# A change to a kernel

A Trainium2 kernel in Tile. Each change is traced through the code before it is run; then its result is given, and at the end why.

## The inputs

From the reference program:

~~~python
kernel_name = 'mk_conv_preact_d2_conv_nchw128_261b6a'
~~~

The reference program's inputs, by name, type and shape:

~~~text
x: float32 [8, 128, 128, 128]
L0_conv_temp_f: float32 [8, 1, 1]
L0_conv_w1: float32 [8, 128, 1, 1]
L0_conv_b1: float32 [8]
L0_conv_bn_gamma: float32 [8]
L0_conv_bn_beta: float32 [8]
L0_conv_bn_mean: float32 [8]
L0_conv_bn_var: float32 [8]
L0_conv_w2: float32 [128, 8, 1, 1]
L0_conv_b2: float32 [128]
L0_conv_projf_w: float32 [128, 256, 1, 1]
L0_conv_temp_s: float32 [8, 1, 1]
L0_conv_q1_w: float32 [128, 128, 1, 1]
L0_conv_q1_b: float32 [128]
L0_conv_k1_w: float32 [128, 128, 1, 1]
L0_conv_k1_b: float32 [128]
L0_conv_v1_w: float32 [128, 128, 1, 1]
L0_conv_v1_b: float32 [128]
L0_conv_q3_w: float32 [64, 2, 3, 3]
L0_conv_q5_w: float32 [64, 2, 5, 5]
L0_conv_k3_w: float32 [64, 2, 3, 3]
L0_conv_k5_w: float32 [64, 2, 5, 5]
L0_conv_v3_w: float32 [64, 2, 3, 3]
L0_conv_v5_w: float32 [64, 2, 5, 5]
L0_conv_c3_w: float32 [64, 2, 3, 3]
L0_conv_c5_w: float32 [64, 2, 5, 5]
L0_conv_projs_w: float32 [128, 256, 1, 1]
L1_conv_W_in: float32 [128, 512]
L1_conv_conv_w: float32 [256, 4]
L1_conv_conv_b: float32 [256]
L1_conv_W_xproj: float32 [256, 40]
L1_conv_W_dt: float32 [8, 256]
L1_conv_b_dt: float32 [256]
L1_conv_A_log: float32 [256, 16]
L1_conv_D_param: float32 [256]
L1_conv_W_out: float32 [256, 128]
~~~

## The kernel

This version passes the check below. Parts that the changes do not touch are left out, as marked.

~~~python
from contextlib import ExitStack
import numpy as np
import concourse.bass as bass
import concourse.tile as tile
from concourse import mybir
from concourse._compat import with_exitstack
F32 = mybir.dt.float32
AF = mybir.ActivationFunctionType
ALU = mybir.AluOpType
AX = mybir.AxisListType
PSUM = bass.MemoryType.PSUM
DRAM = bass.MemoryType.DRAM
B, C, H, W = 8, 128, 128, 128
HW = H * W
NH, HD = 8, 16
NG = C // 2
NK = C // 16
NU = 65
DI, DS, DR = 256, 16, 8
NORM_EPS = 1e-5
L2_EPS = 1e-12
GR = 33
PL = GR * GR
T = 512
_CONSTS = [
# ... lines 26 to 64 left out
_WPACK = ["q", "k", "v", "pf1", "pf2", "ps1", "ps2"]
def _layout(a):
# ... lines 67 to 83 left out
    taps = np.zeros((4, NG, 2, 8, 8, 2, 4, 4), np.float32)
    for n, c in enumerate("qkvc"):
        for y in range(4):
            for x in range(4):
# ... lines 88 to 93 left out
    o["cw"] = a[p + "conv_w"].T.reshape(1, 4 * DI)
    xp = a[p + "W_xproj"].reshape(2, 128, DR + 2 * DS).transpose(1, 0, 2)
    wx = np.zeros((128, 2, 4, 32), np.float32)
    wx[:, :, :2, :DR] = xp[:, :, None, :DR]
# ... lines 98 to 102 left out
    o["same64"] = np.tile(np.eye(64, dtype=np.float32), (2, 1))
    o["gath"] = np.tile(np.eye(32, dtype=np.float32), (4, 1))
    o["wout"] = a[p + "W_out"].reshape(2, 128, C).transpose(1, 0, 2).reshape(128, -1)
    halves = [a[p + n].reshape(2, 128).T for n in ("conv_b", "b_dt", "D_param")]
    o["dvec"] = np.concatenate(halves, 1)
    o["alog"] = a[p + "A_log"].reshape(DI // 32, 32, 4, 4).transpose(2, 1, 3, 0).reshape(128, -1)
    return {n: np.ascontiguousarray(v) for n, v in o.items()}
class InOrder:
    def __init__(self, tc, engine):
        self.tc, self.engine, self.last = tc, engine, None
    def __getattr__(self, name):
        method = getattr(self.engine, name)
        def call(*args, **kwargs):
            made = method(*args, **kwargs)
            if self.last is not None:
                after = mybir.DependencyInfo(mybir.DependencyClass.NoSync, mybir.DependencyReason.DATA)
                self.tc.add_manual_dep(made.ins, self.last, after, reason="in order")
            self.last = made.ins.name
            return made
        return call
@with_exitstack
def tile_kernel(ctx: ExitStack, tc: tile.TileContext, I: dict, out: bass.AP):
    nc = tc.nc
    dram = ctx.enter_context(tc.tile_pool(name="dram", bufs=1, space=DRAM))
    last = ctx.enter_context(tc.tile_pool(name="last", bufs=1))
    layer0 = ctx.enter_context(ExitStack())
    keep = layer0.enter_context(tc.tile_pool(name="keep", bufs=1))
    def scratch(name, shape):
        return dram.tile(shape, F32, name=name)
    XN = scratch("XN", [B, C, HW])
    XR = scratch("XR", [B, C, HW])
    PQKVX = [scratch(f"P{n}", [B, C, 16, PL]) for n in "qkvx"]
    R1 = scratch("R1", [B, NK, HW])
    OFL = scratch("OFL", [B, C, HW])
    VS = scratch("VS", [B, NG, 128, 256])
    LS = scratch("LS", [B, NG, 128, 256])
    X1 = scratch("X1", [B, C, HW])
    cst = keep.tile([128, len(_CONSTS) * 128], F32, name="cst")
    nc.sync.dma_start(cst, I["consts"])
    def const(name, n=1):
        i = _CONSTS.index(name)
        return cst[:, i * 128 : (i + n) * 128]
    eye = const("ident")
    wp = keep.tile([128, len(_WPACK) * 128 + NK], F32, name="wp")
    nc.scalar.dma_start(wp, I["wpack"])
    def weight(name):
        i = _WPACK.index(name)
        return wp[:, i * 128 : (i + 1) * 128]
    w1T = wp[:, len(_WPACK) * 128 :]
    cvec = keep.tile([128, 5], F32, name="cvec")
    nc.scalar.dma_start(cvec, I["cvec"])
    eps = keep.tile([128, 1], F32, name="eps")
    nc.vector.memset(eps, NORM_EPS)
    rF = keep.tile([128, B], F32, name="rF")
    aS = keep.tile([128, B, HD], F32, name="aS")
    aF = keep.tile([128, B, 256], F32, name="aF")
    gn1 = last.tile([128, B, 2], F32, name="gn1")
    def group_norm(pool, psum, stats, scale, shift):
        mv = pool.tile([128, 2], F32, name="gn_mv")
        nc.vector.bn_aggr(mv, stats)
        gm = psum.tile([128, 512], F32, name="gn_gm", tag="ps")
        nc.tensor.matmul(gm[:, 0:1], lhsT=const("group4"), rhs=mv[:, 0:1], start=True, stop=True)
        d = pool.tile([128, 2], F32, name="gn_d")
        nc.vector.tensor_copy(d[:, 0:1], gm[:, 0:1])
        v = pool.tile([128, 1], F32, name="gn_v")
        nc.vector.tensor_tensor(d[:, 1:2], mv[:, 0:1], d[:, 0:1], ALU.subtract)
        nc.vector.scalar_tensor_tensor(v, d[:, 1:2], d[:, 1:2], mv[:, 1:2], ALU.mult, ALU.add)
        gv = psum.tile([128, 512], F32, name="gn_gv", tag="ps")
        nc.tensor.matmul(gv[:, 0:1], lhsT=const("group4"), rhs=v, start=True, stop=True)
        sd = pool.tile([128, 1], F32, name="gn_sd")
        nc.scalar.activation(sd, gv[:, 0:1], AF.Sqrt, bias=eps)
        nc.vector.reciprocal(scale, sd)
        nc.vector.tensor_scalar(shift, d[:, 0:1], scale, -1.0, ALU.mult, ALU.mult)
        return mv
    def attention(pool, psum, gram, r_row, r_col, temp):
        s = pool.tile([128, 128], F32, name="at_s")
        nc.vector.tensor_scalar(s, gram, r_row, None, ALU.mult)
        tp = psum.tile([128, 512], F32, name="at_t", tag="ps")
        nc.tensor.transpose(tp[:, :128], s, eye)
        a = pool.tile([128, 128], F32, name="at_a")
        nc.vector.tensor_scalar(a, tp[:, :128], r_col, temp, ALU.mult, ALU.mult)
        nc.vector.tensor_tensor(a, a, const("mask"), ALU.mult)
        nc.vector.tensor_tensor(a, a, const("neg"), ALU.add)
        mx = pool.tile([128, 1], F32, name="at_m")
        nc.vector.tensor_reduce(mx, a, AX.X, ALU.max, negate=True)
        sm = pool.tile([128, 1], F32, name="at_sum")
        e = pool.tile([128, 128], F32, name="at_e")
        nc.scalar.activation(e, a, AF.Exp, bias=mx, accum_out=sm)
        nc.vector.reciprocal(sm, sm)
        nc.vector.tensor_scalar(e, e, sm, None, ALU.mult)
        return e
    with tc.tile_pool(name="a_x", bufs=4) as xp_, tc.tile_pool(name="a_p", bufs=5) as pp_, tc.tile_pool(
        name="a_t", bufs=2
    ) as tp_, tc.tile_pool(name="a_s", bufs=2) as sp_, tc.tile_pool(name="a_ps", bufs=8, space=PSUM) as psum:
        XQ = HW // 4
        planes = {}
        for b in range(B):
            xts = [xp_.tile([128, XQ], F32, name="xt") for _ in range(4)]
            st = sp_.tile([128, 32, 6], F32, name="st")
            for i in range(4):
                nc.sync.dma_start(xts[i], I["x"][b, :, i * XQ : (i + 1) * XQ])
            for i in range(32):
                nc.vector.bn_stats(st[:, i, :], xts[i // 8][:, i % 8 * 512 : (i % 8 + 1) * 512])
            ss = sp_.tile([128, 2], F32, name="ss")
            mv = group_norm(sp_, psum, st.rearrange("p a b -> p (a b)"), ss[:, 0:1], ss[:, 1:2])
            m = sp_.tile([128, 2], F32, name="m")
            nc.vector.tensor_scalar(m[:, 0:1], mv[:, 0:1], ss[:, 0:1], ss[:, 1:2], ALU.mult, ALU.add)
            nc.vector.tensor_tensor(m[:, 0:1], m[:, 0:1], m[:, 0:1], ALU.mult)
            nc.vector.tensor_scalar(m[:, 1:2], mv[:, 1:2], ss[:, 0:1], ss[:, 0:1], ALU.mult, ALU.mult)
            nc.vector.tensor_tensor(m[:, 0:1], m[:, 0:1], m[:, 1:2], ALU.add)
            nc.scalar.activation(m[:, 1:2], m[:, 0:1], AF.Sqrt)
            nc.vector.tensor_scalar(m[:, 1:2], m[:, 1:2], float(HW), L2_EPS, ALU.mult, ALU.max)
            nc.vector.reciprocal(m[:, 0:1], m[:, 1:2])
            nc.vector.tensor_scalar(rF[:, b : b + 1], m[:, 0:1], 128.0, None, ALU.mult)
            def group(R):
                q = min(R, 31) // 8
                if R == 8 * q:
                    nr = 9 if q == 3 else 8
                    for n in "qkvx":
                        t = planes[n] = pp_.tile([128, 4, 4, 9, GR], F32, name=f"p{n}", tag="planes")
# ... lines 223 to 237 left out
                for n in range(3):
                    ps = psum.tile([128, 4, W], F32, name="a_mm", tag="ps")
                    for y, now in pairs:
                        nc.tensor.matmul(ps[:, y : y + 2], lhsT=weight("qkv"[n]), rhs=now, start=True, stop=True)
                    for e in (0, 2):
# ... lines 243 to 246 left out
                        else:
                            nc.scalar.activation(o, frm, AF.Identity, bias=cvec[:, n : n + 1])
                for y, now in pairs:
                    for e in (0, 2):
# ... lines 251 to 254 left out
                if R in (7, 15, 23, 32):
                    R0, nr = R - r, r + 1
                    for n in range(4):
                        nc.sync.dma_start(
                            PQKVX[n][b, :, :, R0 * GR : (R0 + nr) * GR],
                            ts[n].rearrange("p y x r c -> p (y x) (r c)")[:, :, 0 : nr * GR],
                        )
            px = 1024
            for i in range(HW // px):
                cols = slice(i * px, (i + 1) * px)
                xt = xts[i // 4][:, i % 4 * px : (i % 4 + 1) * px]
                nc.vector.tensor_scalar(xt, xt, ss[:, 0:1], ss[:, 1:2], ALU.mult, ALU.add)
                nc.sync.dma_start(XN[b, :, cols], xt)
                rows = px // W
                n = rows if i else rows - 1
                x0 = XR[b, :, HW - (i * rows + rows - n) * W :]
                if not i:
                    nc.sync.dma_start(XR[b, :, 0:W], xt[:, 0:W])
                nc.sync.dma_start(
                    bass.AP(x0.tensor, x0.offset, [x0.ap[0], [-W, n], [1, W]]),
                    xt[:, (rows - n) * W :].rearrange("p (h w) -> p h w", w=W),
                )
                r1 = tp_.tile([NK, px], F32, name="r1")
                for j in range(px // 512):
                    ps = psum.tile([128, 512], F32, name="a_mr", tag="ps")
                    nc.tensor.matmul(ps[:NK], lhsT=w1T, rhs=xt[:, j * 512 : (j + 1) * 512], start=True, stop=True)
                    nc.scalar.copy(r1[:, j * 512 : (j + 1) * 512], ps[:NK])
                nc.sync.dma_start(R1[b, :, cols], r1)
                group(2 * i)
                group(2 * i + 1)
            group(32)
    with tc.tile_pool(name="b_x", bufs=1) as xp_, tc.tile_pool(name="b_g", bufs=1) as gp_, tc.tile_pool(
        name="b_w", bufs=3
    ) as wk, tc.tile_pool(name="b_s", bufs=2) as sp_, tc.tile_pool(name="b_ps", bufs=8, space=PSUM) as psum:
        xh = xp_.tile([128, C, W], F32, name="xh")
        w2 = gp_.tile([13 * (NK + 1), 13 * C], F32, name="w2")
        nc.sync.dma_start(w2, I["w2blk"])
        bn = gp_.tile([128, 5, NK], F32, name="bn")
        nc.sync.dma_start(bn.rearrange("p a k -> p (a k)"), I["bn"].partition_broadcast(128))
        bs = gp_.tile([128, 2, NK], F32, name="bs")
        nc.scalar.activation(bs[:, 0, :], bn[:, 4, :], AF.Sqrt, bias=eps)
        nc.vector.reciprocal(bs[:, 0, :], bs[:, 0, :])
        nc.vector.tensor_tensor(bs[:, 0, :], bs[:, 0, :], bn[:, 1, :], ALU.mult)
        nc.vector.tensor_tensor(bs[:, 1, :], bn[:, 0, :], bn[:, 3, :], ALU.subtract)
        nc.vector.tensor_tensor(bs[:, 1, :], bs[:, 1, :], bs[:, 0, :], ALU.mult)
        nc.vector.tensor_tensor(bs[:, 1, :], bs[:, 1, :], bn[:, 2, :], ALU.add)
        R = gp_.tile([128, NU, NK + 1], F32, name="R")
        nc.vector.memset(R, 1.0)
        tcm, cm, sm, sneg = const("tc"), const("cm"), const("sm"), const("sneg")
        for b in range(B):
            xn3 = XN[b].rearrange("c (h w) -> h c w", w=W)
            for i in range(8):
                nc.sync.dma_start(xh[:, i * 16 : (i + 1) * 16, :], xn3[:, i * 16 : (i + 1) * 16, :])
            r1h = sp_.tile([128, NK, W], F32, name="r1h")
            nc.scalar.dma_start(r1h, R1[b].rearrange("k (h w) -> h k w", w=W))
            for q in range(2):
                yp = psum.tile([128, 4, 128], F32, name="r_y", tag="ps")
                for k in range(4):
                    nc.tensor.matmul(yp[:, k, :], lhsT=r1h[:, 4 * q + k, :], rhs=tcm, start=True, stop=True)
                ys = wk.tile([128, 4, 128], F32, name="ys")
                nc.scalar.copy(ys, yp)
                rp = psum.tile([128, 512], F32, name="r_x", tag="ps")
                re = rp[:, : 4 * NU].rearrange("p (k s) -> p k s", s=NU)
# ... lines 318 to 320 left out
                for k in range(4):
                    kk = 4 * q + k
                    nc.scalar.activation(
                        R[:, :, kk], re[:, k, :], AF.Relu, bias=bs[:, 1, kk : kk + 1], scale=bs[:, 0, kk : kk + 1]
                    )
            G = gp_.tile([128, NU, C], F32, name="G")
            Gf = G.rearrange("p s c -> p (s c)")
            n13 = 13 * (NK + 1)
            for u in range(5):
                tp = psum.tile([128, 512], F32, name="r_t", tag="ps")
                nc.tensor.transpose(tp[:n13, :128], R[:, u * 13 : (u + 1) * 13, :].rearrange("p s k -> p (s k)"), eye)
                rt = wk.tile([n13, 128], F32, name="rt")
                nc.vector.tensor_copy(rt, tp[:n13, :128])
                for c0 in range(0, 13 * C, 512):
                    n = min(512, 13 * C - c0)
                    gp = psum.tile([128, 512], F32, name="r_g", tag="ps")
                    nc.tensor.matmul(gp[:, :n], lhsT=rt, rhs=w2[:, c0 : c0 + n], start=True, stop=True)
                    nc.scalar.activation(Gf[:, u * 13 * C + c0 : u * 13 * C + c0 + n], gp[:, :n], AF.Sigmoid)
            gram = psum.tile([128, 512], F32, name="f_gram", tag="ps")
            for d in (1, 0):
                xr = xp_.tile([128, C, 64], F32, name="xr")
                for i in range(4):
                    src = XR[b, i * 32 : (i + 1) * 32, :].rearrange("c (h w) -> h c w", w=W)
                    nc.sync.dma_start(xr[:, i * 32 : (i + 1) * 32, :], src[:, :, 64 * d : 64 * d + 64])
                for v in range(64):
                    nc.tensor.matmul(
# ... lines 347 to 350 left out
            fp = psum.tile([128, 512], F32, name="f_t", tag="ps")
# ... lines 352 to 355 left out
            def fft_y(g):
                yp = psum.tile([128, 4, 128], F32, name="x_y", tag="ps")
                for c in range(4):
                    nc.tensor.matmul(yp[:, c, :], lhsT=xh[:, 4 * g + c, :], rhs=tcm, start=True, stop=True)
                ys = wk.tile([128, 4, 128], F32, name="ys")
                nc.scalar.copy(ys, yp)
                live["y", g] = ys
            def fft_x(g):
                ys = live.pop(("y", g))
                xs = psum.tile([128, 4, 128], F32, name="x_x", tag="ps")
                ends = slice(0, 128, 127)
# ... lines 367 to 370 left out
                pr = wk.tile([128, 4, 128], F32, name="pr")
                g0 = G[:, 0, 4 * g : 4 * g + 4]
                gate = bass.AP(g0.tensor, g0.offset, [g0.ap[0], [1, 4], [C, 2], [C, 64]])
                nc.vector.tensor_tensor(
                    pr.rearrange("p c (t s) -> p c t s", t=2), xs.rearrange("p c (t s) -> p c t s", t=2), gate, ALU.mult
                )
                live["p", g] = pr
            def fft_q(g):
                pr = live.pop(("p", g))
                qs = wk.tile([128, 2, 4, 128], F32, name="qs")
                for i in range(2):
                    qp = psum.tile([128, 2, 2, 128], F32, name="x_q", tag="ps")
# ... lines 383 to 388 left out
                    if i:
                        nc.scalar.copy(o, q_)
                    else:
                        nc.vector.tensor_copy(o, q_)
                live["q", g] = qs
            def fft_o(g):
                qs = live.pop(("q", g))
                op = psum.tile([128, 4, 128], F32, name="x_o", tag="ps")
                nc.tensor.matmul(op, lhsT=const("a1"), rhs=qs[:, 0], start=True, stop=False)
                nc.tensor.matmul(op, lhsT=const("a2"), rhs=qs[:, 1], start=False, stop=True)
                if g % 2 == 0:
                    live["o"] = wk.tile([128, 8, 128], F32, name="ya")
                ya = live["o"]
                nc.scalar.activation(ya[:, 4 * (g % 2) : 4 * (g % 2) + 4, :], op, AF.Abs)
                if g % 2:
                    c0 = 4 * (g - 1)
                    nc.gpsimd.dma_start(OFL[b, c0 : c0 + 8].rearrange("c (h w) -> h c w", w=W), ya)
            for g in range(32 + 3):
                for back, step in enumerate((fft_y, fft_x, fft_q, fft_o)):
                    if 0 <= g - back < 32:
                        step(g - back)
    with tc.tile_pool(name="c_w", bufs=1) as cw_, tc.tile_pool(name="c_qk", bufs=1) as qkp, tc.tile_pool(
        name="c_x", bufs=3
    ) as srcp, tc.tile_pool(name="c_v", bufs=6) as vp_, tc.tile_pool(name="c_s", bufs=2) as sp_, tc.tile_pool(
        name="c_ps", bufs=6, space=PSUM
    ) as psum, tc.tile_pool(name="c_gr", bufs=1, space=PSUM) as gps_:
        taps = cw_.tile([128, NG // 4, 4, 4, 32], F32, name="taps")
        for i in range(4):
            nc.sync.dma_start(
                taps[:, 4 * i : 4 * i + 4].rearrange("p g c o m -> p (g c o m)"), I["taps"][:, i * 2048 : (i + 1) * 2048]
            )
        small = const("small")
        sums4, kinds, same16, ofkind = small[:, 0:32], small[:, 32:64], small[:, 64:80], small[:, 80:82]
        def conv(b, cv, gq, use):
            src = srcp.tile([128, 2, PL], F32, name="src")
            for f in range(2):
                nc.sync.dma_start(src[:, f, :], PQKVX[cv][b + f, 8 * gq : 8 * gq + 8].rearrange("c n s -> (c n) s"))
            grid = src.rearrange("p f (i j) -> p f i j", j=GR)
            banks = [psum.tile([128, 2, 256], F32, name="c_mm", tag="ps") for _ in range(4)]
            for o in range(4):
                for r in range(4):
                    rs = slice(32 * r, 32 * r + 32)
                    for s in range(4):
                        y0, x0 = 8 * s + o // 2, o % 2
                        nc.tensor.matmul(
                            banks[r][32 * s : 32 * s + 32].rearrange("p f (i j) -> p f i j", j=32),
                            lhsT=taps[rs, gq, cv, o, :], rhs=grid[rs, :, y0 : y0 + 8, x0 : x0 + 32],
                            start=(o == 0), stop=(o == 3),
                        )
            for r in range(4):
                use(cv, 4 * gq + r, banks[r])
        def squares(cv, g, ps):
            for f in range(2):
                junk = sp_.tile([128, 256], F32, name="junk")
                nc.scalar.activation(junk, ps[:, f], AF.Square, accum_out=sq[:, f, cv, g : g + 1])
        def use_q(cv, g, ps):
            squares(cv, g, ps)
            nc.vector.tensor_scalar(qm[:, 0, g % HD], ps, ofkind[:, 0:1], None, ALU.mult)
            nc.vector.tensor_scalar(qm[:, 1, g % HD], ps, ofkind[:, 1:2], None, ALU.mult)
        def use_k(cv, g, ps):
            squares(cv, g, ps)
            nc.vector.tensor_copy(kk[:, g % HD], ps)
        def use_v(cv, g, ps):
            o = vp_.tile([128, 2, 256], F32, name="vst")
            if g % 2:
                nc.scalar.copy(o, ps)
            else:
                nc.vector.tensor_copy(o, ps)
            nc.scalar.dma_start((VS if cv == 2 else LS)[b : b + 2, g].rearrange("f p n -> p f n"), o)
        for b in range(0, B, 2):
            sq = sp_.tile([128, 2, 2, NG], F32, name="sq")
            at = gps_.tile([128, 2, 3, HD], F32, name="c_at")
            for blk in range(4):
                qm = qkp.tile([128, 2, HD, 2, 256], F32, name="qm")
                kk = qkp.tile([128, HD, 2, 256], F32, name="kk")
                for gq in range(4 * blk, 4 * blk + 4):
                    for cv, use in ((0, use_q), (2, use_v), (1, use_k)):
                        conv(b, cv, gq, use)
                for f in range(2):
                    gram = gps_.tile([128, HD], F32, name="c_gram")
# ... lines 469 to 474 left out
                    gs = sp_.tile([128, HD], F32, name="gs")
# ... lines 476 to 480 left out
                for gq in range(4 * blk, 4 * blk + 4):
                    conv(b, 3, gq, use_v)
            for f in range(2):
                rn = sp_.tile([128, 2, HD], F32, name="rn")
# ... lines 485 to 487 left out
                rq = sp_.tile([128, 1], F32, name="rq")
                nc.vector.tensor_tensor(rn[:, 0], rn[:, 0], same16, ALU.mult)
                nc.vector.tensor_reduce(rq, rn[:, 0], AX.X, ALU.add)
                a = sp_.tile([128, HD], F32, name="at_a")
                nc.vector.tensor_tensor(a, at[:, f, 0], rn[:, 1], ALU.mult)
                nc.vector.tensor_scalar(a, a, rq, cvec[:, 4:5], ALU.mult, ALU.mult)
                mx = sp_.tile([128, 1], F32, name="at_m")
                nc.vector.tensor_reduce(mx, a, AX.X, ALU.max, negate=True)
                sm = sp_.tile([128, 1], F32, name="at_sum")
                nc.scalar.activation(a, a, AF.Exp, bias=mx, accum_out=sm)
                nc.vector.reciprocal(sm, sm)
                nc.vector.tensor_scalar(aS[:, b + f, :], a, sm, None, ALU.mult)
    with tc.tile_pool(name="d_o", bufs=1) as op_, tc.tile_pool(name="d_v", bufs=2) as vp_, tc.tile_pool(
        name="d_k", bufs=3
    ) as kp, tc.tile_pool(
        name="d_w", bufs=3
    ) as wk, tc.tile_pool(name="d_s", bufs=2) as sp_, tc.tile_pool(name="d_ps", bufs=8, space=PSUM) as psum:
        RB = 4
        of = op_.tile([128, W, RB, H // RB], F32, name="of")
        for b in range(B):
            ab = sp_.tile([128, 128], F32, name="ab")
            nc.vector.tensor_tensor(
                ab.rearrange("p (a g) -> p a g", g=HD), const("blocks").rearrange("p (a g) -> p a g", g=HD),
                aS[:, b, :].unsqueeze(1).to_broadcast([128, NH, HD]), ALU.mult,
            )
            mp = psum.tile([128, 512], F32, name="d_m", tag="ps")
            nc.tensor.matmul(mp[:, :128], lhsT=ab, rhs=weight("ps1"), start=True, stop=True)
            mT = sp_.tile([128, 128], F32, name="mT")
            nc.vector.tensor_copy(mT, mp[:, :128])
            st = sp_.tile([128, 32, 6], F32, name="st")
            live = {}
            def mix(i):
                xn = kp.tile([128, RB, W], F32, name="d_xn")
                nc.sync.dma_start(xn.rearrange("p h w -> p (h w)"), XN[b, :, i * RB * W : (i + 1) * RB * W])
                ker = kp.tile([128, RB, 3, 128], F32, name="ker")
                nc.sync.dma_start(ker, I["ker"][:, i * RB : (i + 1) * RB])
                pq = wk.tile([128, RB, 256], F32, name="pq")
                for j in range(0, RB, 2):
                    ps = psum.tile([128, 2, 256], F32, name="d_a", tag="ps")
                    for r in range(2):
                        nc.tensor.matmul(ps[:, r, :], lhsT=xn[:, j + r, :], rhs=aF[:, b, :], start=True, stop=True)
                    nc.vector.tensor_copy(pq[:, j : j + 2, :], ps)
                live[i] = (pq, ker)
            def back(i):
                pq, ker = live.pop(i)
                sq = wk.tile([128, RB, 2, 128], F32, name="sq")
                for j in range(0, RB, 2):
                    ps = psum.tile([128, 2, 256], F32, name="d_b", tag="ps")
# ... lines 536 to 552 left out
            for i in range(HW // 512):
                px = slice(i * 512, (i + 1) * 512)
                ld = {}
                for name, frm in (("of", OFL), ("x", I["x"])):
                    ld[name] = wk.tile([128, 512], F32, name=f"d_{name}")
                    nc.sync.dma_start(ld[name], frm[b, :, px])
                if i % 4 == 0:
                    for name, frm in (("vs", VS), ("ls", LS)):
                        band[name] = vp_.tile([128, 16, 4, 32], F32, name=f"d_{name}")
                        of_ = frm[b].rearrange("g (s k n) m -> s k g n m", s=4, k=2)[i // 8]
                        for kd in range(2):
                            nc.sync.dma_start(
                                band[name][64 * kd : 64 * kd + 64].rearrange("p n i j -> p n (i j)"),
                                of_[kd][:, :, i // 4 % 2 * 128 : i // 4 % 2 * 128 + 128],
# ... lines 567 to 569 left out
                ps = psum.tile([128, 512], F32, name="d_p", tag="ps")
# ... lines 571 to 575 left out
                x1 = wk.tile([128, 512], F32, name="x1")
                nat = [t.rearrange("p (y j e) -> p y e j", y=4, e=4) for t in (x1, ld["x"])]
                nc.vector.tensor_tensor(nat[0], ps.rearrange("p (y e j) -> p y e j", y=4, e=4), nat[1], ALU.add)
                nc.vector.bn_stats(st[:, i, :], x1)
                nc.gpsimd.dma_start(X1[b, :, px], x1)
            group_norm(sp_, psum, st.rearrange("p a b -> p (a b)"), gn1[:, b, 0:1], gn1[:, b, 1:2])
    layer0.close()
    NCH = HW // T
    NQ, NM, NR, NBK = 4, 4, 32, DI // 32
    ND, NTB = 64, T // 128
    QR = 32
    with tc.tile_pool(name="e_c", bufs=1) as cp, tc.tile_pool(name="e_w", bufs=2) as wk, tc.tile_pool(
        name="e_h", bufs=3
    ) as hp, tc.tile_pool(name="e_d", bufs=3, space=DRAM) as dp, tc.tile_pool(
        name="e_y", bufs=1, space=PSUM
    ) as yps, tc.tile_pool(name="e_b", bufs=2, space=PSUM) as hbp, tc.tile_pool(
        name="e_g", bufs=2, space=PSUM
    ) as psum:
        def fixed(name, shape, src):
            t = cp.tile(shape, F32, name=name)
            nc.sync.dma_start(t if len(shape) == 2 else t.rearrange("p a b -> p (a b)"), src)
            return t
        gath = fixed("gath", [128, NR], I["gath"])
        same = fixed("same", [128, ND], I["same64"])
        unit = fixed("unit", [128, 128], I["consts"][:, 0:128])
        win = fixed("win", [128, 2 * DI], I["win"])
        wx = fixed("wx", [128, 2, 128], I["wx"])
        wdt = fixed("wdt", [128, 128], I["wdt"])
        wout = fixed("wout", [128, 2, C], I["wout"])
        dv = fixed("dv", [128, 6], I["dvec"])
        conv_b, b_dt, d_par = dv[:, 0:2], dv[:, 2:4], dv[:, 4:6]
        dg = cp.tile([128, 2, 128], F32, name="dg")
        for h in range(2):
            nc.vector.tensor_scalar(dg[:, h, :], unit, d_par[:, h : h + 1], None, ALU.mult)
        A = fixed("A", [128, NM, NBK], I["alog"])
        nc.scalar.activation(A, A, AF.Exp)
        nc.vector.tensor_scalar(A, A, -1.0, None, ALU.mult)
        wf = cp.tile([128, 4, DI], F32, name="wf")
        nc.sync.dma_start(wf.rearrange("p a d -> p (a d)"), I["cw"].partition_broadcast(128))
        for k in range(4):
            nc.vector.tensor_tensor(wf[:, k, :], wf[:, k, :], win[:, 0:DI], ALU.mult)
        state = cp.tile([128, NM, NBK], F32, name="state")
        ch = {}
        total = B * NCH
        RT = T // W
        image = {}
        pe, dve, act, gps = (InOrder(tc, e) for e in (nc.tensor, nc.vector, nc.scalar, nc.gpsimd))
        def load(i):
            b, k = divmod(i, NCH)
            xin = wk.tile([128, T], F32, name="xin")
            nc.sync.dma_start(xin, X1[b, :, k * T : (k + 1) * T])
            ch[i] = {"xin": xin}
        def rows_of(b, r0):
            t = wk.tile([128, W, QR], F32, name="acc")
            nc.sync.dma_start(t, X1[b].rearrange("c (w h) -> c w h", h=H)[:, :, r0 : r0 + QR])
            image[b, r0] = t
        def halves(t):
            return t.rearrange("p (x j t) -> p x j t", x=2, t=ND)
        def paired(t):
            return t.rearrange("p (j x t) -> p x j t", x=2, t=ND)
        def norm(i):
            b, k = divmod(i, NCH)
            c = ch[i]
            u = c["u"] = wk.tile([128, 3 + T], F32, name="u")
            act.activation(u[:, 3:], c.pop("xin"), AF.Identity, bias=gn1[:, b, 1:2], scale=gn1[:, b, 0:1])
            if k:
                act.copy(u[:, 0:3], ch[i - 1]["u"][:, T : T + 3])
            else:
                gps.memset(u[:, 0:3], 0.0)
        def conv(i, h, part):
            c = ch[i]
            if part == 0:
                c["xcp", h] = psum.tile([128, T], F32, name="e_xc", tag="ps")
            for t in (2 * part, 2 * part + 1):
                pe.matmul(
                    c["xcp", h], lhsT=wf[:, t, h * 128 : (h + 1) * 128], rhs=c["u"][:, t : t + T],
                    start=(t == 0), stop=(t == 3),
                )
        def conv_act(i):
            c = ch[i]
            c["xc"] = wk.tile([128, 2, T], F32, name="xc")
            for h in range(2):
                act.activation(c["xc"][:, h, :], c.pop(("xcp", h)), AF.Silu, bias=conv_b[:, h : h + 1])
        def gate(i):
            c = ch[i]
            c["sz"] = wk.tile([128, 2, T], F32, name="sz")
            for h in range(2):
                ps = psum.tile([128, T], F32, name="e_z", tag="ps")
                pe.matmul(ps, lhsT=win[:, DI + h * 128 : DI + (h + 1) * 128], rhs=c["u"][:, 3:], start=True, stop=True)
                act.activation(c["sz"][:, h, :], ps, AF.Silu)
        def xproj(i):
            c = ch[i]
            ps = c["xp"] = psum.tile([128, T], F32, name="e_x", tag="ps")
            for h in range(2):
                pe.matmul(ps, lhsT=wx[:, h, :], rhs=c["xc"][:, h, :], start=(h == 0), stop=(h == 1))
        def xproj_act(i):
            c = ch[i]
            c["dbl"] = wk.tile([128, T], F32, name="dbl")
            act.copy(paired(c["dbl"]), halves(c.pop("xp")))
            d = dp.tile([DS, T], F32, name="cd")
            for x in range(2):
                nc.sync.dma_start(halves(d)[:, x], paired(c["dbl"][64 + DS : 96, :])[:, x])
            t = c["c"] = wk.tile([128, NM, T], F32, name="crep")
            for q in range(NQ):
                to = t[q * NR : (q + 1) * NR].rearrange("p m t -> p (m t)")
                nc.sync.dma_start(to, d[NM * q : NM * q + NM].rearrange("m t -> (m t)").partition_broadcast(NR))
        def step_sizes(i):
            c = ch[i]
            for h in range(2):
                ps = c["dp", h] = psum.tile([128, T], F32, name="e_dt", tag="ps")
                rs = slice(32 * h, 32 * h + 32)
                pe.matmul(ps, lhsT=wdt[rs, :], rhs=paired(c["dbl"][rs, :]), start=True, stop=True)
        def step_sizes_act(i):
            c = ch[i]
            c["dl"] = wk.tile([128, 2, T], F32, name="dl", bufs=1)
            d = dp.tile([2, 128, T], F32, name="dld")
            for h in range(2):
                act.activation(c["dl"][:, h, :], c.pop(("dp", h)), AF.Softplus, bias=b_dt[:, h : h + 1])
            nc.sync.dma_start(d.rearrange("h p t -> p h t"), c["dl"])
            for h in range(2):
                t = c["dlr", h] = wk.tile([128, 4, T], F32, name="dlrep", bufs=3)
                for q in range(NQ):
                    nc.sync.dma_start(t[q * NR : (q + 1) * NR], d[h].rearrange("(k r) t -> r k t", r=NR))
        def drive(i):
            c = ch[i]
            c["du"] = wk.tile([128, 2, T], F32, name="du", bufs=1)
            dl = c.pop("dl")
            for h in range(2):
                gps.tensor_tensor(paired(c["du"][:, h, :]), halves(dl[:, h, :]), halves(c["xc"][:, h, :]), ALU.mult)
        def turn(i):
            c = ch[i]
            for j in range(NTB):
                if j % 2 == 0:
                    c["dt", j // 2] = psum.tile([128, 2, DI], F32, name="e_t", tag="ps")
                for h in range(2):
                    pe.transpose(
                        c["dt", j // 2][:, j % 2, h * 128 : (h + 1) * 128], c["du"][:, h, j * 128 : (j + 1) * 128], unit
                    )
        def turn_act(i):
            c = ch[i]
            c["duT"] = wk.tile([128, NTB, DI], F32, name="duT")
            for j in range(0, NTB, 2):
                act.copy(c["duT"][:, j : j + 2, :], c.pop(("dt", j // 2)))
        def turn_b(i):
            c = ch[i]
            ps = c["bp"] = psum.tile([128, T], F32, name="e_bt", tag="ps")
            rs = slice(64, 96)
            for j in range(NTB):
                pe.transpose(ps[:, 32 * j : 32 * j + 32], c["dbl"][rs, j * 128 : (j + 1) * 128], unit[rs, rs])
        def turn_b_act(i):
            c = ch[i]
            c["bt"] = wk.tile([128, NTB, DS], F32, name="bt")
            act.copy(c["bt"], c.pop("bp")[:, : NTB * 32].rearrange("p (j n) -> p j n", n=32)[:, :, :DS])
        def diagonals(i, mp, j):
            c = ch[i]
            if j == 0:
                c["bd", mp] = wk.tile([128, NTB, NQ, ND, 2], F32, name="bd")
            for q in range(NQ):
                for m in range(2):
                    n = NM * q + 2 * mp + m
                    act.activation(c["bd", mp][:, j, q, :, m], same, AF.Identity, scale=c["bt"][:, j, n : n + 1])
        ST = 16
        def there(i):
            return 0 <= i < total
        def where(n):
            i, s = divmod(n, ST)
            return i, s // 8, s // 4 % 2, s % 4
        dAs, hbs, hss, hcs = {}, {}, {}, {}
        def decay(n):
            i, mp, h, k = where(n)
            for j in range(2):
                dA = hp.tile([128, T], F32, name="dA", bufs=10)
                kk = 4 * h + k
                act.activation(dA, ch[i]["dlr", h][:, k, :], AF.Exp, scale=A[:, 2 * mp + j, kk : kk + 1])
                dAs[n, j] = dA
        def product(n):
            i, mp, h, k = where(n)
            hb = hbs[n] = hbp.tile([128, T, 2], F32, name="hb")
            bd, duT = ch[i]["bd", mp], ch[i]["duT"]
            kk = 4 * h + k
            for j in range(NTB):
                for x in range(2):
                    rs, t = slice(ND * x, ND * x + ND), x * T // 2 + ND * j
                    for q in range(NQ):
                        qs = slice(q * NR, (q + 1) * NR)
                        pe.matmul(
                            hb[qs, t : t + ND, :], lhsT=duT[rs, j, kk * NR : (kk + 1) * NR], rhs=bd[rs, j, q],
                            start=True, stop=True, skip_group_check=True, tile_position=(ND * x, q * NR),
                        )
        def scan(n):
            i, mp, h, k = where(n)
            hb = hbs.pop(n)
            hs = hss[n] = hp.tile([128, 2, T], F32, name="hs")
            for j in range(2):
                m, kk = 2 * mp + j, 4 * h + k
                h0 = state[:, m, kk : kk + 1] if i % NCH else 0.0
                dve.tensor_tensor_scan(hs[:, j, :], dAs.pop((n, j)), hb[:, :, j], h0, ALU.mult, ALU.add)
        def keep_state(n):
            i, mp, h, k = where(n)
            kk = 4 * h + k
            act.copy(state[:, 2 * mp : 2 * mp + 2, kk], hss.pop(n)[:, :, T - 1])
        def weigh(n):
            i, mp, h, k = where(n)
            hc = hcs[n] = hp.tile([128, 2, T], F32, name="hc", bufs=7)
            gps.tensor_tensor(hc, hss[n], ch[i]["c"][:, 2 * mp : 2 * mp + 2, :], ALU.mult)
        def skip(i):
            c = ch[i]
            c["y"] = yps.tile([128, 2, T], F32, name="y")
            for h in range(2):
                for k in range(4):
                    ks = slice(k * NR, (k + 1) * NR)
                    pe.matmul(
                        c["y"][ks, h, :], lhsT=dg[:, h, ks], rhs=c["xc"][:, h, :],
                        start=True, stop=False, skip_group_check=True,
                    )
        def add(i, g):
            for j in range(2):
                for k in range(4):
                    pe.matmul(
                        ch[i]["y"][k * NR : (k + 1) * NR, g % 2, :], lhsT=gath, rhs=hcs[ST * i + 4 * g + k][:, j, :],
                        start=False, stop=(g > 1 and j == 1), skip_group_check=True,
                    )
            for k in range(4):
                del hcs[ST * i + 4 * g + k]
        def gated(i):
            c = ch[i]
            c["yt"] = wk.tile([128, 2, T], F32, name="yt", bufs=1)
            dve.tensor_tensor(c["yt"], c.pop("y"), c["sz"], ALU.mult)
        def project(i):
            c = ch[i]
            ps = c["o"] = psum.tile([128, T], F32, name="e_o", tag="ps")
            for h in range(2):
                pe.matmul(ps, lhsT=wout[:, h, :], rhs=c["yt"][:, h, :], start=(h == 0), stop=(h == 1))
        def residual(i):
            b, k = divmod(i, NCH)
            r = k * RT % QR
            acc = image[b, k * RT - r]
            o = acc[:, :, r : r + RT].rearrange("p w h -> p h w")
            dve.tensor_tensor(o, ch[i].pop("o").rearrange("p (h w) -> p h w", w=W), o, ALU.add)
            if r + RT == QR:
                to = out[b].rearrange("c (w h) -> c w h", h=H)[:, :, k * RT - r : k * RT - r + QR]
                nc.scalar.dma_start(to, image.pop((b, k * RT - r)))
        beside = [
            (0, 1, lambda i: conv(i, 1, 1)),
            *((s, 0, lambda i, j=j: diagonals(i, 1, j)) for j, s in enumerate((0, 1, 2, 4))),
            (2, 1, conv_act),
            (2, -1, lambda i: add(i, 3)),
            (3, -1, gated),
            (4, 0, skip),
            (5, 1, xproj),
            (6, 1, xproj_act),
            (6, 0, lambda i: add(i, 0)),
            (7, 1, step_sizes),
            (8, 1, turn_b),
            (9, 1, turn_b_act),
            (9, 1, drive),
            (9, -1, project),
            (10, -1, residual),
            (10, 0, lambda i: add(i, 1)),
            *((s, 1, lambda i, j=j: diagonals(i, 0, j)) for j, s in enumerate((10, 11, 13, 14))),
            (11, 1, turn),
            (12, 1, turn_act),
            (11, 2, norm),
            (12, 2, lambda i: conv(i, 0, 0)),
            (13, 2, lambda i: conv(i, 0, 1)),
            (14, 0, lambda i: add(i, 2)),
            (15, 2, lambda i: conv(i, 1, 0)),
        ]
        first = [
            (3, 1, gate),
            (8, 1, step_sizes_act),
        ]
        LEAD = 3
        for n in range(-2 * ST, (total + 1) * ST):
            i, s = divmod(n, ST)
            if s == 0:
                if there(i + 2):
                    load(i + 2)
                if there(i) and i % NCH * RT % QR == 0:
                    rows_of(i // NCH, i % NCH * RT)
            if there((n - 1) // ST):
                keep_state(n - 1)
            for step, rel, f in first:
                if step == s and there(i + rel):
                    f(i + rel)
            if there((n + LEAD) // ST):
                decay(n + LEAD)
            if there((n + 1) // ST):
                product(n + 1)
            if there(i):
                scan(n)
            for step, rel, f in beside:
                if step == s and there(i + rel):
                    f(i + rel)
            if there(i):
                weigh(n)
            if s == ST - 1:
                ch.pop(i - 1, None)
def kernel(**inputs):
    import concourse.bacc as bacc
    from concourse.bass_utils import run_bass_kernel_spmd
    nc = bacc.Bacc("TRN2", target_bir_lowering=False, num_devices=1)
    arrays, ins = {}, {}
    for name, a in _layout(inputs).items():
        arrays[f"in_{name}"] = a
        ins[name] = nc.dram_tensor(f"in_{name}", a.shape, mybir.dt.from_np(a.dtype), kind="ExternalInput").ap()
    out = nc.dram_tensor("out_0", (B, C, HW), F32, kind="ExternalOutput").ap()
    with tile.TileContext(nc) as tc:
        tile_kernel(tc, ins, out)
    r = run_bass_kernel_spmd(nc, [arrays], core_ids=[0])
    return r.results[0]["out_0"].reshape(B, C, H, W)
~~~

## The check

Each version is built for the chip and then run in the instruction-level simulator with its race detector on. The run must end, and the outputs must be finite and agree with the reference within bounds. A version can fail by a data race, a semaphore race, a deadlock, NaN or inf, wrong values, a read of memory that it has not written, or a refusal by the build. The simulator fills memory that was never written with NaN and refuses most reads of bytes that still belong to an earlier tile. Tile gives a tile its slot at its first write; tiles of one tag take their slots in the order in which the code first writes them, while other ready work may be reordered; a deadlock over slots is found when the kernel is built.

## Change 1, to the kernel above

~~~diff
--- before.py
+++ after.py
@@ -670,15 +670,18 @@
                 pe.matmul(ps, lhsT=wx[:, h, :], rhs=c["xc"][:, h, :], start=(h == 0), stop=(h == 1))
         def xproj_act(i):
             c = ch[i]
-            c["dbl"] = wk.tile([128, T], F32, name="dbl")
+            c["dbl"] = wk.tile([128, T], F32, name="dbl", bufs=1)
             act.copy(paired(c["dbl"]), halves(c.pop("xp")))
-            d = dp.tile([DS, T], F32, name="cd")
+            d = c["cd"] = dp.tile([DS, T], F32, name="cd")
             for x in range(2):
                 nc.sync.dma_start(halves(d)[:, x], paired(c["dbl"][64 + DS : 96, :])[:, x])
-            t = c["c"] = wk.tile([128, NM, T], F32, name="crep")
+            repeat_c(i, 0)
+        def repeat_c(i, mp):
+            t = ch[i]["c", mp] = wk.tile([128, 2, T], F32, name="crep", bufs=3)
             for q in range(NQ):
+                m = NM * q + 2 * mp
                 to = t[q * NR : (q + 1) * NR].rearrange("p m t -> p (m t)")
-                nc.sync.dma_start(to, d[NM * q : NM * q + NM].rearrange("m t -> (m t)").partition_broadcast(NR))
+                nc.sync.dma_start(to, ch[i]["cd"][m : m + 2].rearrange("m t -> (m t)").partition_broadcast(NR))
         def step_sizes(i):
             c = ch[i]
             for h in range(2):
@@ -696,6 +699,7 @@
                 t = c["dlr", h] = wk.tile([128, 4, T], F32, name="dlrep", bufs=3)
                 for q in range(NQ):
                     nc.sync.dma_start(t[q * NR : (q + 1) * NR], d[h].rearrange("(k r) t -> r k t", r=NR))
+            repeat_c(i, 1)
         def drive(i):
             c = ch[i]
             c["du"] = wk.tile([128, 2, T], F32, name="du", bufs=1)
@@ -722,18 +726,15 @@
             rs = slice(64, 96)
             for j in range(NTB):
                 pe.transpose(ps[:, 32 * j : 32 * j + 32], c["dbl"][rs, j * 128 : (j + 1) * 128], unit[rs, rs])
-        def turn_b_act(i):
-            c = ch[i]
-            c["bt"] = wk.tile([128, NTB, DS], F32, name="bt")
-            act.copy(c["bt"], c.pop("bp")[:, : NTB * 32].rearrange("p (j n) -> p j n", n=32)[:, :, :DS])
-        def diagonals(i, mp, j):
-            c = ch[i]
-            if j == 0:
-                c["bd", mp] = wk.tile([128, NTB, NQ, ND, 2], F32, name="bd")
-            for q in range(NQ):
-                for m in range(2):
-                    n = NM * q + 2 * mp + m
-                    act.activation(c["bd", mp][:, j, q, :, m], same, AF.Identity, scale=c["bt"][:, j, n : n + 1])
+        def diagonals(i, mp):
+            c = ch[i]
+            t = c["bd", mp] = wk.tile([128, NTB, NQ, ND, 2], F32, name="bd", bufs=3)
+            for j in range(NTB):
+                to = [128, NQ, ND, 2]
+                b = c["bp"][:, 32 * j : 32 * j + DS].rearrange("p (q m) -> p q m", m=NM)[:, :, 2 * mp : 2 * mp + 2]
+                dve.tensor_tensor(
+                    t[:, j], same.unsqueeze(1).unsqueeze(3).to_broadcast(to), b.unsqueeze(2).to_broadcast(to), ALU.mult
+                )
         ST = 16
         def there(i):
             return 0 <= i < total
@@ -744,7 +745,7 @@
         def decay(n):
             i, mp, h, k = where(n)
             for j in range(2):
-                dA = hp.tile([128, T], F32, name="dA", bufs=10)
+                dA = hp.tile([128, T], F32, name="dA", bufs=9)
                 kk = 4 * h + k
                 act.activation(dA, ch[i]["dlr", h][:, k, :], AF.Exp, scale=A[:, 2 * mp + j, kk : kk + 1])
                 dAs[n, j] = dA
@@ -765,7 +766,7 @@
         def scan(n):
             i, mp, h, k = where(n)
             hb = hbs.pop(n)
-            hs = hss[n] = hp.tile([128, 2, T], F32, name="hs")
+            hs = hss[n] = hp.tile([128, 2, T], F32, name="hs", bufs=4)
             for j in range(2):
                 m, kk = 2 * mp + j, 4 * h + k
                 h0 = state[:, m, kk : kk + 1] if i % NCH else 0.0
@@ -777,7 +778,7 @@
         def weigh(n):
             i, mp, h, k = where(n)
             hc = hcs[n] = hp.tile([128, 2, T], F32, name="hc", bufs=7)
-            gps.tensor_tensor(hc, hss[n], ch[i]["c"][:, 2 * mp : 2 * mp + 2, :], ALU.mult)
+            gps.tensor_tensor(hc, hss[n], ch[i]["c", mp], ALU.mult)
         def skip(i):
             c = ch[i]
             c["y"] = yps.tile([128, 2, T], F32, name="y")
@@ -799,13 +800,12 @@
                 del hcs[ST * i + 4 * g + k]
         def gated(i):
             c = ch[i]
-            c["yt"] = wk.tile([128, 2, T], F32, name="yt", bufs=1)
-            dve.tensor_tensor(c["yt"], c.pop("y"), c["sz"], ALU.mult)
+            dve.tensor_tensor(c["sz"], c.pop("y"), c["sz"], ALU.mult)
         def project(i):
             c = ch[i]
             ps = c["o"] = psum.tile([128, T], F32, name="e_o", tag="ps")
             for h in range(2):
-                pe.matmul(ps, lhsT=wout[:, h, :], rhs=c["yt"][:, h, :], start=(h == 0), stop=(h == 1))
+                pe.matmul(ps, lhsT=wout[:, h, :], rhs=c["sz"][:, h, :], start=(h == 0), stop=(h == 1))
         def residual(i):
             b, k = divmod(i, NCH)
             r = k * RT % QR
@@ -816,8 +816,8 @@
                 to = out[b].rearrange("c (w h) -> c w h", h=H)[:, :, k * RT - r : k * RT - r + QR]
                 nc.scalar.dma_start(to, image.pop((b, k * RT - r)))
         beside = [
-            (0, 1, lambda i: conv(i, 1, 1)),
-            *((s, 0, lambda i, j=j: diagonals(i, 1, j)) for j, s in enumerate((0, 1, 2, 4))),
+            (0, 1, lambda i: conv(i, 1, 0)),
+            (1, 1, lambda i: conv(i, 1, 1)),
             (2, 1, conv_act),
             (2, -1, lambda i: add(i, 3)),
             (3, -1, gated),
@@ -826,20 +826,19 @@
             (6, 1, xproj_act),
             (6, 0, lambda i: add(i, 0)),
             (7, 1, step_sizes),
-            (8, 1, turn_b),
-            (9, 1, turn_b_act),
             (9, 1, drive),
             (9, -1, project),
-            (10, -1, residual),
+            (9, 1, turn_b),
+            (10, 1, lambda i: diagonals(i, 0)),
             (10, 0, lambda i: add(i, 1)),
-            *((s, 1, lambda i, j=j: diagonals(i, 0, j)) for j, s in enumerate((10, 11, 13, 14))),
-            (11, 1, turn),
-            (12, 1, turn_act),
-            (11, 2, norm),
-            (12, 2, lambda i: conv(i, 0, 0)),
-            (13, 2, lambda i: conv(i, 0, 1)),
+            (11, 1, lambda i: diagonals(i, 1)),
+            (11, -1, residual),
+            (12, 1, turn),
+            (12, 2, norm),
+            (13, 1, turn_act),
             (14, 0, lambda i: add(i, 2)),
-            (15, 2, lambda i: conv(i, 1, 0)),
+            (14, 2, lambda i: conv(i, 0, 0)),
+            (15, 2, lambda i: conv(i, 0, 1)),
         ]
         first = [
             (3, 1, gate),
~~~

### Trace

1. The diff hunk by hunk.
 - `xproj_act`: tag `dbl` goes from 2 slots to 1. The DRAM tile `cd` is kept as `c["cd"]`. The repeat of C moves to `repeat_c(i, mp)`, with tiles [128, 2, T], tag `crep`, 3 slots.
 - `step_sizes_act`: ends with `repeat_c(i, 1)`.
 - `turn_b_act` and tile `bt` go. `diagonals(i, mp)` now runs on `dve`, reading PSUM `c["bp"]` directly. Tag `bd` gets 3 slots.
 - `dA` goes from 10 slots to 9; `hs` from 3 to 4. `weigh` indexes `["c", mp]`.
 - `gated` writes into `c["sz"]` in place of `yt`; `project` reads `c["sz"]`.
 - `beside`: conv, turn_b, diagonals, residual, turn, turn_act and norm are moved.

2. Space in SBUF, per partition: `dbl` -2 KiB, `crep` 16 to 12 KiB, `bt` -512 B, `bd` 8 KiB each so +8 KiB, `dA` -2 KiB, `hs` +4 KiB, `yt` -4 KiB. The net is -512 B. PSUM is untouched: `y` 2 banks, `hb` 2 x 2, `ps` 2, which makes 8.

3. `repeat_c` shapes. `to` is [32, 1024]; the source `cd[m:m+2]` flattened is 1024 elements broadcast to 32. With m = 4q + 2mp, the pair matches the old slice `2 * mp : 2 * mp + 2` of row group q. The values are the same.

4. Are three `crep` slots enough? Name the block of chunk B by B. (B+1,0) is written at step 6 and takes the slot of (B-1,1), whose last `weigh` was step 15 of block B-1. (B+1,1) is written in step 8 and takes the slot of (B,0), last read by `weigh` at step 7. Both releases are earlier in the code. `weigh` picks mp = s // 8, so each name exists before it is read.

5. `dbl` with one slot: written at step 6, read by the `cd` DMAs, by `step_sizes` at step 7 and by `turn_b` at step 9. The next write is step 6 of the following block, after all of them.

6. `diagonals` on the Vector engine. `same` becomes [128,1,64,1] and is broadcast to [128,4,64,2]; `b` is [128,4,2], then [128,4,1,2], broadcast to the same. Entry (q, d, m) is same[p,d] times column 32j + 4q + 2mp + m, equal to the old scale. One input is SBUF and one PSUM; the Trainium skill's PSUM page allows at most one tensor input from PSUM, which is met. Three free dimensions are also used by the `pr` multiply. `turn_b` writes all 128 columns of `bp` that are read from.

7. `ps` slots, two in all. Steps 14 and 0 take the two conv tiles, both read at step 2. `gate` at step 3 uses two, `xproj` at 5 one, `step_sizes` at 7 two, read at 8. Step 9 takes `o`, then `bp`. Steps 10 and 11 read `bp`, and `residual` at 11 reads `o`. `turn` at 12 takes both, `turn_act` at 13 frees them. Each request follows its release in code order.

8. `dA` with 9 slots: `decay(n+3)` asks with steps n to n+2 live, 6 tiles, and needs 8. The older tiles are freed by `scan(n-1)`, which is emitted earlier. No trouble.

9. `bd` with 3 slots: (B+1,0) is written at step 10 and (B+1,1) at step 11 of block B. The latter takes the slot of (B,0), last read by `product(7)` at step 6. Sound.

10. `sz` now. Its line is untouched: `c["sz"] = wk.tile([128, 2, T], F32, name="sz")`, in pool `e_w` with `bufs=2`. The list `first` holds `(3, 1, gate)`, so in block B step 3 writes sz(B+1). `gated` is `(3, -1, ...)` and `project` is `(9, -1, ...)`. Trips: block -1 writes sz(0), block 0 writes sz(1), block 1 writes sz(2). The third tile needs the slot of sz(0).

11. Who reads sz(0) last? Before the change it was `gated(0)` in block 1, step 3. That line comes after `gate(2)` in the code, but on another engine: it needs `add(0, 3)` from step 2 and `scan` of step 3, whose dA came from step 0 and whose product came from step 2. None of these waits for an activation behind `gate(2)`, so the old order could proceed. Now `project(0)`, at block 1 step 9, reads `rhs=c["sz"][:, h, :]`, so the slot is released only after it.

12. Can `project(0)` run while `gate(2)`'s first activation waits for the slot? The wrapper `InOrder` records each call on `act` as following the previous one, and the same holds for `pe` and `dve`.
 - In block 1 step 3, `gate(2)` comes before `decay(n + LEAD)`, so the decay of step 6 and all later ones sit behind it on `act`.
 - `scan` of step 6 needs `dAs` from that decay. Scans can go only as far as step 5.
 - `hb` has 2 slots, so `product` of step 8, emitted at step 7, needs the release by `scan` of step 6. It cannot start.
 - `project(0)` at step 9 comes behind that product on `pe`.
 The chain is: gate(2) activation, project(0), product of step 8, scan of step 6, decay of step 6, gate(2) activation. It closes on itself.

13. Could something break the circle? The `ps` tiles make it tighter: `gate(2)` fills both `ps` slots, and `xproj` at step 5 needs one that only the stuck activation can free. `LEAD` is 3, so no later decay was issued in advance. The extra `hs` slot and the 9 `dA` slots do not reach step 6. Reordering is forbidden by the recorded order on each engine, and tiles of tag `sz` are first written in code order. Total is 8 x 32 = 256 chunks, so block 1 exists. The circle holds.

14. The rest of the moved work: `norm` at step 12 writes u(i+2), with u(i) last read by `gate` and conv in block i-1, long before. `turn` at step 12 reads `du` from step 9; `duT` is copied at 13, before the first product of the next chunk at step 15. These are in order. The left-out lines are in earlier phases or host layout and do not bear on this.

15. Weighing: arithmetic, shapes, space, `crep`, `bp` and `bd` all hold. The one fault is the in-place `sz`, whose life grew from step 3 to step 9 of the following block with still two slots, while its successor is written ahead of that on an in-order engine. It is certain on every schedule, and a deadlock over slots is found at build, before any value can be wrong. The forecast is a deadlock.

Verdict before the run: it deadlocks (chance of passing: 3 in 100).

### Result

The version deadlocked.

~~~text
DeadlockException: Deadlock detected!
Tile acc_72614 (needed by I-72615, InstDMACopy from kernel.py::630) is waiting for a slot of tag 'acc' (without tag= or offset=, a tile's tag is its name) of pool 'e_w' (bufs=2); all of that tag's slots are held by acc_59391, acc_65995.
Tile xin_61858 (needed by I-61859, InstDMACopy from kernel.py::626) is waiting for a slot of tag 'xin' (without tag= or offset=, a tile's tag is its name) of pool 'e_w' (bufs=2); all of that tag's slots are held by xin_60204, xin_61031.
Tile sz_60352 (needed by I-60355, InstActivation from kernel.py::116) is waiting for a slot of tag 'sz' (without tag= or offset=, a tile's tag is its name) of pool 'e_w' (bufs=2); all of that tag's slots are held by sz_59261, sz_59530.
Tile e_x_60495 (needed by I-60496, InstMatmult from kernel.py::116) is waiting for a slot of tag 'ps' of pool 'e_g' (bufs=2); all of that tag's slots are held by e_z_60353, e_z_60356.
If the tiles on a line above must be live at the same time, raise bufs= for their tag or give some of them another tag.
  line 882, in kernel: with tile.TileContext(nc) as tc:
~~~

## Trying a fix

Trace step 12 found this fault. Tile sz_60352 is sz(2), awaited by activation I-60355; sz_59261 and sz_59530 are sz(0) and sz(1). The two e_z tiles, e_z_60353 and e_z_60356, hold both `ps` slots, so e_x_60495 waits. Acc_72614 and xin_61858 wait behind that stall.

~~~diff
--- before.py
+++ after.py
@@ -842,5 +842,5 @@
         ]
         first = [
-            (3, 1, gate),
+            (14, 1, gate),
             (8, 1, step_sizes_act),
         ]
~~~

At step 14, `gate(i + 1)` follows `project(i - 1)` of step 9, so its `sz` slot is free. `turn_act` at 13 has freed both `ps` slots, and `gate` empties its own before conv takes one. `u(i + 1)` survives until `norm` at step 12 of the next block, and `sz` is first read two blocks later. No bytes are added. The remaining risk is a fault that the build stop hid, such as in the new diagonals. Chance of passing: 88 in 100.

The patched version passed the check.

The run confirms that moving `gate` to step 14 removes the deadlock and that the change's other lines pass. The patched version was not run on a chip. The patch cures the fault: `project(i - 1)` now precedes the write that needs its slot. It gives up eleven steps of the lead that `gate` had over `gated`, and no part of the change. A third `sz` slot would also break the circle, but it takes 4 KiB more. Counted from the printed shapes, this phase already holds about 207 KiB per partition, against the roughly 208 KiB that the Trainium skill's SBUF page gives as usable, so it would fit only if space were freed elsewhere.

## Why change 1 failed

The rule is that a tile's slot is free only after its last reader, so on engines kept in code order that reader must not sit behind the write that wants the slot. It comes from the code: the slot count of `sz`, the order of first writes and `InOrder`. Before the change `gated` was the last reader, at step 3. It rested on `add` of step 2 and on earlier vector work, none of it behind the waiting activation.

On a chip. The build stops while the instructions are being ordered, so no program exists and nothing reaches a chip.

The trace in hindsight. The forecast was right. Steps 10 to 13 decided it, and they hold. Of the two chains, the `ps` one of step 13 is met first: `pe` stops at `xproj` of step 5, before the product of step 8 in step 12's chain.

Step 14 is false in "u(i) last read by `gate` and conv in block i-1": where chunk i+1 has `k` nonzero, `norm(i+1)` copies `ch[i - 1]["u"][:, T : T + 3]`, which is u(i), at step 12 of that block. That still comes a block before u(i+2) is written. In the patched version `gate(i)` reads u(i) at step 14 of the same block, also before that write.

The recounts of space (-512 B), `crep`, `bd` and `dA` hold. The patched version keeps those lines, so its pass settles them for the check.

To carry over. When an in-place rewrite removes a buffer, find the new last reader of the reused tile and compare its place with the first write of the tile one full slot cycle later. If that write comes earlier in code, check whether in-order engines or another tag whose slots are all held, in SBUF or PSUM, put the reader behind it.
